# A change to a kernel

A Trainium2 kernel in raw Bass. Each change is traced through the code before it is run; then its result is given, and at the end why.

## The inputs

From the reference program:

~~~python
kernel_name = 'mk_flamingo_gated_d1_seqx_r8_f0e491'
~~~

The reference program's inputs, by name, type and shape:

~~~text
x: float32 [4, 256, 256]
ctx_512: float32 [4, 256, 64]
g_xattn: float32 [1]
g_ffn: float32 [1]
L0_xattn_q_norm_w: float32 [256]
L0_xattn_k_norm_w: float32 [64]
L0_xattn_w_out: float32 [256, 256]
L0_ffn_wq: float32 [256, 2048]
L0_ffn_bq: float32 [2048]
L0_ffn_wk: float32 [256, 2048]
L0_ffn_bk: float32 [2048]
L0_ffn_wv: float32 [256, 2048]
L0_ffn_bv: float32 [2048]
L0_ffn_wo: float32 [2048, 256]
L0_ffn_bo: float32 [256]
L0_ffn_ln1_w: float32 [256]
L0_ffn_ln1_b: float32 [256]
L0_ffn_ln2_w: float32 [256]
L0_ffn_ln2_b: float32 [256]
L0_ffn_w_gate: float32 [256, 4]
L0_ffn_we1: float32 [4, 256, 256]
L0_ffn_be1: float32 [4, 256]
L0_ffn_we2: float32 [4, 256, 256]
L0_ffn_be2: float32 [4, 256]
~~~

## The kernel

This version passes the check below. Parts that the changes do not touch are left out, as marked.

~~~python
from contextlib import ExitStack
import numpy as np
import concourse.bass as bass
from concourse import mybir
F32 = mybir.dt.float32
F32R = mybir.dt.float32r
BF16 = mybir.dt.bfloat16
I32 = mybir.dt.int32
ALU = mybir.AluOpType
ACT = mybir.ActivationFunctionType
AX = mybir.AxisListType
P = 128
B, S, D = 4, 256, 256
NT = B * S // P
KT = D // P
XH, XG, XD = 16, 4, 16
XS = 8
XP = 12
VP, VZ = 128, 96
H, HD = 16, 128
NP = H // 2
U = 2 * B
NU = NP * U
LEAD = 6
E, I, IT = 4, 256, 2
NE = E * IT
WE_CUT = (KT * E * I + NE * D) // NP
BIG = 1e30
EPS = 1e-5
RSQRT_SEED = 1597463007.0
C_ID, C_MASK, C_XCOS, C_XSIN, C_RCOSQ, C_RSINQ, C_RCOSK, C_RSINK, C_TIE = 0, 128, 384, 416, 448, 704, 960, 1216, 1472
C_END = 1488
B_BQ, B_BK, B_L1W, B_L1B, B_L2W, B_L2B, B_BE1, B_END = 0, 16, 32, 34, 36, 38, 40, 48
R_QW, R_KW, R_BO, R_GX, R_GF, R_END = 0, 256, 320, 576, 577, 578
W_Q, W_K, W_V = 0, 1, 2
def build_kernel(nc, x, ctx_in, cst, cols, rows, bv, wqkv, wo, w_out_t, w_gate, be2, we, out):
    with ExitStack() as stack:
        def sb(name, shape, dt=F32):
            return stack.enter_context(nc.sbuf_tensor(name, shape, dt))
        def ps(name, shape=(P, 512), dt=F32):
            return stack.enter_context(nc.psum_tensor(name, list(shape), dt))
        def sem(name):
            return stack.enter_context(nc.semaphore(name))
# ... lines 44 to 54 left out
        hH = sb("hH", [P, KT, NT * P], F32R)
        hL = sb("hL", [P, KT, NT * P], F32R)
# ... lines 57 to 73 left out
        QT = room[:, 0:4 * NT * P].rearrange("p (c n) -> p c n", c=4)
        V = sb("V", [P, NT, 256])
# ... lines 76 to 78 left out
        PR = sb("PR", [P, 2, 512])
# ... lines 80 to 86 left out
        we1H = weH[:, 0:2048].rearrange("p (k n) -> p k n", k=KT)
        we1L = weL[:, 0:2048].rearrange("p (k n) -> p k n", k=KT)
        we2H = weH[:, 2048:4096].rearrange("p (e n) -> p e n", e=NE)
        we2L = weL[:, 2048:4096].rearrange("p (e n) -> p e n", e=NE)
        G = sb("G", [P, 2, 512])
        GH = o_parts[:, :, :].rearrange("p m (k n) -> p m k n", k=IT)
        GL = qk_parts[:, :, :].rearrange("p m (k n) -> p m k n", k=IT)
# ... lines 94 to 102 left out
        WC = sb("WC", [P, 2, 2, P])
        WS = sb("WS", [P, 2, 2, P])
        qf, qf2, qr = G[:, 0, 0:256], G[:, 0, 256:512], G[:, 1, 0:256]
        on = sb("on", [P, 2, D])
        onT = sb("onT", [P, KT, 2, P])
        nxm = sb("nxm", [P, 2, 4])
        rden = sb("rden", [P, 2, 2, 4])
        WKC = sb("WKC", [P, 2, 64])
        WKS = sb("WKS", [P, 2, 64])
# ... lines 112 to 114 left out
        nh = sb("nh", [P, 2, D])
        hT = sm[:, :, :].rearrange("p a n -> p (a n)")[:, 0:512].rearrange("p (k n) -> p k n", k=KT)
        bank = [ps(f"bank{n}") for n in range(8)]
        S_B = bank[0:2]
        PT_B = bank[2:4]
        O_B = bank[4:6]
        M_B = bank[6:8]
# ... lines 122 to 125 left out
        bf_ready dve_seq pool_seq ssk_done wtab_ready va_ready qn_ready q_parts qpack_ready kpack_ready
        m6_pe m7_pe m6_free m7_free s_pe s_max s_exp pt_pe pt_copy_act pt_copy_dve pv_pe oT_ready o_pe o_done tanh_done
        nh_ready yacc_init hT_ready hH_ready h_ready we_half we_ready
        wqk_ready wqk_half wqk_bias wv_ready wv_half wo_ready wo_half b_recip c_gmax c_gexp c_gdiff chunk_pe chunk_f chunk_cos chunk_sw rope_done
        b_s b_max b_exp b_norm b_pt b_ptcopy b_pv b_oH b_oL b_wo b_yadd v_pe v_ready
        c_nh c_tr c_hT c_hH c_h c_logit c_comb c_combT_pe c_combT c_be c_init c_mid c_gelu c_gH c_gL c_exp_pe c_acc c_fin"""
        s = {n: sem(n) for n in names.split()}
        def wait(eng, name, value):
            eng.wait_ge(s[name], value)
# ... lines 135 to 137 left out
        def piece(k):
            g, j = divmod(k, 3)
            return (g, 0, [4 * g + n for n in range(4)]) if j == 0 else (g, 1, [4 * g + 2 * (j - 1) + n for n in range(2)])
        M6, M7 = [("Q", 0, 0, 0), ("Q", 0, 0, 1)], [("K", b) for b in range(B)]
        for b in range(B):
            M6 += [("Q", b, 1, 0), ("Q", b, 1, 1)] + ([("OT", b - 1)] if b else [])
            M6 += [("Q", b + 1, 0, 0), ("Q", b + 1, 0, 1)] if b + 1 < B else []
            M7 += [("PJ", b), ("NT", b)]
        M6 += [("OT", B - 1)]
        m6 = {e: n for n, e in enumerate(M6)}
        m7 = {e: n for n, e in enumerate(M7)}
        NPX = XP * B
        def copied_by_act(p):
            return p % 3 != 0
        def copier(p):
            by_act = [copied_by_act(n) for n in range(p + 1)]
            return ("pt_copy_act", sum(by_act)) if by_act[p] else ("pt_copy_dve", p + 1 - sum(by_act))
        def steps(eng, step, peeled=1):
            for j in range(U):
                step(0, j)
            with eng.Fori(1, NP - peeled) as i:
                for j in range(U):
                    step(i, j)
            for i in range(NP - peeled, NP):
                for j in range(U):
                    step(i, j)
            for j in range(4):
                step(NP, j)
        def unit(i, j, lag):
            if not isinstance(i, int):
                return True
            return 0 <= U * i + j - lag < NU
        def chunk_at(j):
            return (j + LEAD) % 4, (j + LEAD) // 4 % 2
        def v_event(i, j):
            return j % 2 == 1 and (not isinstance(i, int) or (i < NP and B * i + (j + 3) // 2 < B * NP))
        def pt_copy(eng, p):
            eng.wait_ge(s["pt_pe"], p + 1)
            if p >= 2:
                eng.wait_ge(s["pv_pe"], p - 1)
            copy = eng.tensor_copy if eng is nc.vector else eng.copy
            copy(PTs[:, p % 2, :], PT_B[p % 2][:, :]).then_inc(s[copier(p)[0]], 1)
        h2T = qk_room[:, :, :].rearrange("p a n -> p (a n)").rearrange("p (k n) -> p k n", k=KT)
        second_nh = (nh, on)
        def output_bank(m):
            return bank[5 if isinstance(m, int) and m == NU // 2 - 1 else 7]
        def out_bank(m, hf):
            return bank[(6, 2)[m % 2] + hf]
        bank_bf = [bank[n][:, :].bitcast(BF16) for n in (6, 7)]
        block = stack.enter_context(nc.Block())
        @block.sync
        def _(sp):
            for b in range(B):
                sp.dma_start(x_sb[:, 2 * b:2 * b + 2, :], x_v[:, 2 * b:2 * b + 2, :]).then_inc(s[f"d_x{b}"], 16)
                if b == 0:
                    sp.dma_start(cst_sb[:, 0:C_RCOSQ], cst[:, 0:C_RCOSQ]).then_inc(s["d_cst"], 16)
            sp.dma_start(cols_sb[:, :], cols).then_inc(s["d_cols"], 16)
# ... lines 195 to 207 left out
            def swap(n, q):
                sp.wait_ge(s["chunk_f"], n + 1)
                sp.dma_start(qk_sw[0:64, q, :], qk_f[64:128, q, :]).then_inc(s[f"d_sw{q}"], 16)
                sp.dma_start(qk_sw[64:128, q, :], qk_f[0:64, q, :]).then_inc(s[f"d_sw{q}"], 16)
            for n in range(LEAD):
                swap(n, n % 2)
            def step(i, j):
                if unit(i, j, -LEAD):
                    swap(U * i + j + LEAD, j % 2)
            steps(sp, step)
            for b in range(B):
# ... lines 219 to 222 left out
        def _(pool):
            seq = [0]
            def link(ins):
                seq[0] += 1
                ins.then_inc(s["pool_seq"], 1)
                pool.wait_ge(s["pool_seq"], seq[0])
# ... lines 229 to 232 left out
            for t in range(2):
                def table(col, heads):
                    return cst_sb[:, col + t * XD:col + (t + 1) * XD].unsqueeze(1).to_broadcast([P, heads, XD])
                w = rows_sb[:, R_KW:R_KW + 64].rearrange("p (h d) -> p h d", d=XD)
                c, sn = table(C_XCOS, 4), table(C_XSIN, 4)
# ... lines 238 to 275 left out
            def low_qk(c, p):
                r, k = divmod(c, 2)
                col = B_BQ + 16 * k + 2 * p + r
                pool.tensor_copy(qk_bias[:, c:c + 1], cols_sb[:, bass.ds(col, 1)]).then_inc(s["wqk_bias"], 1)
                pool.wait_ge(s["wqk_half"], 4 * p + c + 1)
                pool.tensor_tensor(wqkL[:, c], stg[:, k, :, r * HD:(r + 1) * HD], wqkH[:, c].bitcast(F32),
                                   ALU.subtract).then_inc(s["wqk_ready"], 1)
            def low_v(p):
                pool.wait_ge(s["wv_half"], p + 1)
                pool.tensor_tensor(wvL[:, :, :], stg[:, W_V, :, :], wvH[:, :, :].bitcast(F32), ALU.subtract).then_inc(s["wv_ready"], 1)
            def low_o(p):
                pool.wait_ge(s["wo_half"], p + 1)
                pool.tensor_tensor(woL[:, :, :], stgo[:, :, :], woH[:, :, :].bitcast(F32), ALU.subtract).then_inc(s["wo_ready"], 1)
# ... lines 289 to 312 left out
            def hidden_low(b):
                pool.wait_ge(s["hH_ready"], b + 1)
                cut = slice(256 * b, 256 * (b + 1))
                pool.tensor_tensor(hL[:, :, cut], hT[:, :, :], hH[:, :, cut].bitcast(F32), ALU.subtract).then_inc(s["h_ready"], 1)
                pool.wait_ge(s["nh_ready"], b + 1)
                y = yacc[:, 2 * b:2 * b + 2, :]
                pool.tensor_tensor(y, y, rows_sb[:, R_BO:R_BO + D].unsqueeze(1).to_broadcast([P, 2, D]), ALU.add).then_inc(s["yacc_init"], 1)
            def rope_sin(sw_count, q, k):
                pool.wait_ge(s[f"d_sw{q}"], sw_count)
                col = C_RSINK if k else C_RSINQ
                v = qk_sw[:, q, :].rearrange("p (b t) -> p b t", b=2)
                pool.tensor_tensor(v, v, cst_sb[:, col:col + 256].unsqueeze(1).to_broadcast([P, 2, 256]), ALU.mult).then_inc(s["chunk_sw"], 1)
# ... lines 325 to 331 left out
            def step(i, j):
                more = not (isinstance(i, int) and i >= NP - 1)
                if more and j < 4:
                    low_qk(j, i + 1)
                if j == 3 and not (isinstance(i, int) and (i == 0 or i >= NP)):
                    low_o(i)
                if more and j == 4:
                    low_v(i + 1)
                if j == 7 and not (isinstance(i, int) and i >= NP):
                    pool.wait_ge(s["we_half"], i + 1)
                    cut = bass.ds(WE_CUT * i, WE_CUT)
                    pool.tensor_tensor(weL[:, cut], stge[:, :], weH[:, cut].bitcast(F32), ALU.subtract).then_inc(s["we_ready"], 1)
                if unit(i, j, -LEAD):
                    rope_sin(32 * (4 * i + (j + LEAD) // 2 + 1), j % 2, j % 2)
            steps(pool, step)
            def hidden_low2(b):
                pool.wait_ge(s["c_hH"], b + 1)
                cut = slice(256 * b, 256 * (b + 1))
                pool.tensor_tensor(hL[:, :, cut], h2T[:, :, cut], hH[:, :, cut].bitcast(F32), ALU.subtract).then_inc(s["c_h"], 1)
            def middle_low(n):
                pool.wait_ge(s["c_gH"], n + 1)
                pool.tensor_tensor(GL[:, (n // 2) % 2, n % 2, :], G[:, n % 2, :], GH[:, (n // 2) % 2, n % 2, :].bitcast(F32),
                                   ALU.subtract).then_inc(s["c_gL"], 1)
# ... lines 355 to 361 left out
        def _(act):
# ... lines 363 to 370 left out
            def q_evac(b, X, t):
                n = m6["Q", b, X, t]
                act.wait_ge(s["m6_pe"], n + 1)
                act.activation(qT[:, X, t, :, :].rearrange("p h n -> p (h n)"), bank_bf[0][:, :], ACT.Copy).then_inc(s["m6_free"], 1)
            def o_evac(b):
                act.wait_ge(s["m6_pe"], m6["OT", b] + 1)
                act.activation(onT[:, :, :, :].rearrange("p k t n -> p (k t n)"), bank[6][:, :], ACT.Copy).then_inc(s["m6_free"], 1)
            def h_high(b):
                act.wait_ge(s["hT_ready"], b + 1)
                act.activation(hH[:, :, 256 * b:256 * (b + 1)], hT[:, :, :], ACT.Copy).then_inc(s["hH_ready"], 1)
            def oT_evac(m):
                act.wait_ge(s["pv_pe"], 3 * m + 3)
                if m >= 2:
                    act.wait_ge(s["o_pe"], m - 1)
                act.activation(oT[:, m % 2, :], bank[4][:, 0:256], ACT.Copy).then_inc(s["oT_ready"], 1)
# ... lines 386 to 416 left out
            def chunk_out(n, q, c, guard):
                act.wait_ge(s["chunk_pe"], n + 1)
                if guard:
                    act.wait_ge(s["rope_done"], n - 1)
                act.activation(qk_f[:, q, :], O_B[q][:, :], ACT.Identity, bias=qk_bias[:, c:c + 1]).then_inc(s["chunk_f"], 1)
# ... lines 422 to 426 left out
            def step(i, j):
                T = U * i + j
                q = j % 2
                more = not (isinstance(i, int) and i >= NP - 1)
                if unit(i, j, 0):
                    act.wait_ge(s["b_max"], T + 1)
                    if unit(i, j, 2):
                        act.wait_ge(s["b_pt"], T - 1)
                    for t in range(2):
                        a, e = ((0, P), (P, 3 * P))[t]
                        ins = act.activation(PR[:, q, a:e], sm[:, q, a:e], ACT.Exp, bias=nm[:, q, t:t + 1], scale=-1.0,
                                             accum_out=rs[:, q, t:t + 1])
                        ins.then_inc(s["b_exp"], 1)
                if unit(i, j, -LEAD):
                    if 2 <= j < 6:
                        act.wait_ge(s["wqk_bias"], 4 * (i + 1) + j - 2 + 1)
                    chunk_out(T + LEAD, q, chunk_at(j)[0], True)
                if unit(i, j, 1):
                    act.wait_ge(s["b_pt"], T)
                    if unit(i, j, 3):
                        act.wait_ge(s["b_pv"], T - 2)
                    act.activation(PTs[:, 1 - q, 0:384], bank[2][:, 0:384], ACT.Copy).then_inc(s["b_ptcopy"], 1)
                if unit(i, j, 2):
                    act.wait_ge(s["b_pv"], T - 1)
                    if unit(i, j, 6):
                        act.wait_ge(s["b_wo"], 4 * i + (j - 2) // 2 - 1)
                    act.activation(oH[:, ((j - 2) // 2) % 2, q, :], bank[3][:, 0:256], ACT.Copy).then_inc(s["b_oH"], 1)
                if more and j < 4:
                    if j == 0:
                        act.wait_ge(s["d_wqkv"], 16 * (i + 2))
                    r, k = divmod(j, 2)
                    act.activation(wqkH[:, j], stg[:, k, :, r * HD:(r + 1) * HD], ACT.Copy).then_inc(s["wqk_half"], 1)
                if j == 3 and not (isinstance(i, int) and (i == 0 or i >= NP)):
                    act.wait_ge(s["d_wo"], 16 * (i + 1))
                    act.wait_ge(s["b_wo"], 4 * i)
                    act.activation(woH[:, :, :], stgo[:, :, :], ACT.Copy).then_inc(s["wo_half"], 1)
                if more and j == 4:
                    act.wait_ge(s["v_pe"], 4 * i + 4)
                    act.activation(wvH[:, :, :], stg[:, W_V, :, :], ACT.Copy).then_inc(s["wv_half"], 1)
                if j == 0 and not (isinstance(i, int) and (i == 0 or i >= NP)):
                    act.wait_ge(s["we_ready"], i)
                    act.dma_start(stge[:, :], we[bass.ds(i, 1)].rearrange("a p n -> (a p) n")).then_inc(s["d_we"], 16)
                if j == 5 and not (isinstance(i, int) and (i == 0 or i >= NP - 1)):
                    act.wait_ge(s["wo_ready"], i + 1)
                    act.dma_start(stgo[:, :, :], wo[bass.ds(i + 1, 1)].rearrange("a p w n -> (a p) w n")).then_inc(s["d_wo"], 16)
                if j == 6 and not (isinstance(i, int) and i >= NP):
                    act.wait_ge(s["d_we"], 16 * (i + 1))
                    act.activation(weH[:, bass.ds(WE_CUT * i, WE_CUT)], stge[:, :], ACT.Copy).then_inc(s["we_half"], 1)
                if j == 6 and not (isinstance(i, int) and i >= NP - 2):
                    act.wait_ge(s["wqk_ready"], 4 * (i + 2))
                    act.wait_ge(s["wv_ready"], i + 2)
                    act.dma_start(stg[:, :, :, :], wqkv[bass.ds(i + 2, 1)].rearrange("a p w k n -> (a p) w k n")).then_inc(s["d_wqkv"], 16)
            steps(act, step, 2)
            def hidden_high2(b):
                act.wait_ge(s["c_hT"], b + 1)
                act.activation(hH[:, :, 256 * b:256 * (b + 1)], h2T[:, :, 256 * b:256 * (b + 1)], ACT.Copy).then_inc(s["c_hH"], 1)
            hidden_high2(0)
            hidden_high2(1)
            act.wait_ge(s["b_wo"], NU // 2)
            for n in range(2 * NE):
                if n in (2, 4):
# ... lines 488 to 493 left out
                c, m = divmod(n, NE)
                act.wait_ge(s["c_mid"], n + 1)
                if n >= 2:
                    act.wait_ge(s["c_gL"], n - 1)
# ... lines 498 to 504 left out
        def _(dve):
            seq = [0]
            def link(ins):
                seq[0] += 1
                ins.then_inc(s["dve_seq"], 1)
                dve.wait_ge(s["dve_seq"], seq[0])
            def rsqrt_seed(v, y, t):
                link(dve.tensor_scalar(t.bitcast(I32), v.bitcast(I32), 1, None, ALU.logical_shift_right))
                link(dve.tensor_scalar(y.bitcast(I32), t.bitcast(I32), -1.0, RSQRT_SEED, ALU.mult, ALU.add))
            def rsqrt_step(v, y, t):
                link(dve.scalar_tensor_tensor(t, y, -0.5, y, ALU.mult, ALU.mult))
                link(dve.tensor_tensor(t, t, v, ALU.mult))
                link(dve.scalar_tensor_tensor(y, t, 1.5, y, ALU.add, ALU.mult))
            def rsqrt(v, y, t):
                rsqrt_seed(v, y, t)
                for _ in range(3):
                    rsqrt_step(v, y, t)
# ... lines 522 to 524 left out
            SM = lambda a, n: small[:, a:a + n]
            q_scale = lambda n: 32 + n if n < 2 else 54 + n
            def stats(first, last):
                for t in range(first, last):
                    if t % 2 == 0:
                        dve.wait_ge(s[f"d_x{t // 2}"], 16)
                    ins = dve.bn_stats(bnst[:, t, :], x_sb[:, t, :])
                link(ins)
                for t in range(first, last):
                    ins = dve.bn_aggr(mv[:, t, :], bnst[:, t, :])
                link(ins)
# ... lines 536 to 540 left out
            def norm_q(b):
                if b:
                    dve.wait_ge(s["q_parts"], 2 * b)
                for t in range(2):
                    n = 2 * b + t
                    ins = dve.tensor_scalar(qn[:, t, :], x_sb[:, n, :], mv[:, n, 0:1], small[:, q_scale(n):q_scale(n) + 1], ALU.subtract, ALU.mult)
                ins.then_inc(s["qn_ready"], 1)
# ... lines 548 to 570 left out
            def pack(b, X):
                dve.wait_ge(s["q_parts"], 2 * b + X + 1)
                v = qpack[:, X, :, :, :, :].rearrange("p t h s d -> p (t h) s d")
                dve.tensor_copy(v[:, :, 1, :], v[:, :, 0, :])
                dve.tensor_copy(v[:, :, 2, :], v[:, :, 0, :])
                dve.tensor_copy(v[:, :, 4, :], v[:, :, 3, :])
                dve.tensor_copy(v[:, :, 5, :], v[:, :, 3, :])
                dve.tensor_copy(v[:, :, 7, :], v[:, :, 6, :]).then_inc(s["qpack_ready"], 1)
            def k_out(b):
                dve.wait_ge(s["m7_pe"], m7["K", b] + 1)
                dve.tensor_copy(kT[:, b, :, :].rearrange("p g n -> p (g n)"), bank_bf[1][:, :]).then_inc(s["m7_free"], 1)
            k_out(0)
            pack(0, 0)
# ... lines 584 to 591 left out
            def norm_out(m):
                b, g = divmod(m, XG)
                dve.wait_ge(s["o_pe"], m + 1)
                if g == 0 and b:
                    dve.wait_ge(s["m6_pe"], m6["OT", b - 1] + 1)
                o = bank[5][:, 0:256].rearrange("p (t h d) -> p t h d", t=2, h=4)
                r = rden[:, m % 2, :, :]
                dve.reciprocal(r.unsqueeze(3), o[:, :, :, XD:XD + 1]).then_inc(s["o_done"], 1)
                dve.wait_ge(s["o_done"], 2 * m + 1)
                ins = dve.tensor_tensor(on[:, :, 64 * g:64 * (g + 1)].rearrange("p t (h d) -> p t h d", d=XD), o[:, :, :, 0:XD],
                                        r.unsqueeze(3).to_broadcast([P, 2, 4, XD]), ALU.mult)
                ins.then_inc(s["o_done"], 1)
            def residual(b, phase):
                v, y, w = SM(112, 4), SM(116, 4), SM(120, 4)
                xb = x_sb[:, 2 * b:2 * b + 2, :]
                if phase == 0:
                    dve.wait_ge(s["m7_pe"], m7["PJ", b] + 1)
                    dve.wait_ge(s["tanh_done"], 1)
                    ins = dve.scalar_tensor_tensor(xb.rearrange("p t n -> p (t n)"), bank[7][:, :], small[:, 96:97],
                                                   xb.rearrange("p t n -> p (t n)"), ALU.mult, ALU.add)
                    ins.then_inc(s["m7_free"], 1)
                if phase == 1:
                    dve.wait_ge(s["m7_free"], m7["PJ", b] + 1)
                    for t in range(2):
                        ins = dve.bn_stats(bnst[:, t, :], x_sb[:, 2 * b + t, :])
                    link(ins)
                    for t in range(2):
                        ins = dve.bn_aggr(mv[:, 2 * b + t, :], bnst[:, t, :])
                    link(ins)
                if phase == 2:
                    dve.tensor_scalar(v[:, 0:2], mv[:, 2 * b:2 * b + 2, 1], EPS, None, ALU.add)
                    link(dve.tensor_scalar(v[:, 2:4], mv[:, 2 * b:2 * b + 2, 1], 1.0 + EPS, EPS * EPS, ALU.mult, ALU.add))
                    rsqrt_seed(v, y, w)
                if 3 <= phase <= 5:
                    rsqrt_step(v, y, w)
                if phase == 5:
                    for t in range(2):
                        n = 2 * b + t
                        ins = dve.tensor_scalar(yacc[:, n, :], x_sb[:, n, :], mv[:, n, 0:1], y[:, t:t + 1], ALU.subtract, ALU.mult)
                    if b:
                        dve.wait_ge(s["m7_pe"], m7["NT", b - 1] + 1)
                    for t in range(2):
                        n = 2 * b + t
                        ins = dve.tensor_scalar(nh[:, t, :], x_sb[:, n, :], mv[:, n, 0:1], y[:, 2 + t:3 + t], ALU.subtract, ALU.mult)
                    ins.then_inc(s["nh_ready"], 1)
            def affine(b, dst, bank_n, w, bias):
                for k in range(KT):
                    ins = dve.tensor_scalar(dst[:, k, :], bank[bank_n][:, 256 * k:256 * (k + 1)], cols_sb[:, w + k:w + k + 1],
                                            cols_sb[:, bias + k:bias + k + 1], ALU.mult, ALU.add)
                return ins
            def hidden_t(b):
                dve.wait_ge(s["m7_pe"], m7["NT", b] + 1)
                if b == 0:
                    dve.wait_ge(s["d_cols"], 16)
                else:
                    dve.wait_ge(s["h_ready"], b)
                ins = affine(b, hT, 7, B_L1W, B_L1B)
                ins.then_inc(s["m7_free"], 1)
                dve.wait_ge(s["m7_free"], m7["NT", b] + 1)
                dve.memset(small[:, 110:111], 0.0).then_inc(s["hT_ready"], 1)
            for p in range(NPX):
                b, k = divmod(p, XP)
                g, t, heads = piece(k)
                dve.wait_ge(s["s_pe"], p + 1)
                if p >= 2:
                    dve.wait_ge(s["s_exp"], p - 1)
                dve.tensor_reduce(nxm[:, p % 2, 0:len(heads)], S_B[p % 2][:, :].rearrange("p (h n) -> p h n", h=len(heads)),
                                  AX.X, ALU.max, negate=True).then_inc(s["s_max"], 1)
                if p >= 2 and not copied_by_act(p - 2):
                    pt_copy(dve, p - 2)
                if p == 0:
# ... lines 663 to 677 left out
            for p in range(NPX - 2, NPX):
                if not copied_by_act(p):
                    pt_copy(dve, p)
            norm_out(NPX // 3 - 2)
            hidden_t(B - 2)
            norm_out(NPX // 3 - 1)
            def rope_cos(n, q, c, cols_):
                dve.wait_ge(s["chunk_f"], n + 1)
                col = C_RCOSK if c % 2 else C_RCOSQ
                dve.tensor_tensor(QT[:, c, cols_].rearrange("p (b t) -> p b t", b=2), qk_f[:, q, :].rearrange("p (b t) -> p b t", b=2),
                                  cst_sb[:, col:col + 256].unsqueeze(1).to_broadcast([P, 2, 256]), ALU.mult).then_inc(s["chunk_cos"], 1)
            def rope_add(n, q, c, cols_):
                dve.wait_ge(s["chunk_sw"], n + 1)
                dve.wait_ge(s["chunk_cos"], n + 1)
                dve.tensor_tensor(QT[:, c, cols_], QT[:, c, cols_], qk_sw[:, q, :], ALU.add).then_inc(s["rope_done"], 1)
            def v_out(m, b, p):
                dve.wait_ge(s["v_pe"], m + 1)
                bias = bv_sb[:, bass.ds(256 * p, 256)].unsqueeze(1).to_broadcast([P, 2, 256])
                dve.tensor_tensor(V[:, 2 * b:2 * b + 2, :], bank[6][:, :].rearrange("p (t n) -> p t n", t=2), bias, ALU.add).then_inc(s["v_ready"], 1)
            groups = (slice(0, 512), slice(512, 1024))
            dve.wait_ge(s["d_bv"], 16)
            dve.wait_ge(s["d_rope"], 16)
            residual(B - 1, 0)
            residual(B - 1, 1)
            rope_cos(0, 0, 0, groups[0])
            v_out(0, 0, 0)
            for phase in (2, 3, 4, 5):
                residual(B - 1, phase)
            rope_cos(1, 1, 1, groups[0])
            rope_add(0, 0, 0, groups[0])
            hidden_t(B - 1)
            rope_add(1, 1, 1, groups[0])
            rope_cos(2, 0, 2, groups[0])
            v_out(1, 1, 0)
            rope_add(2, 0, 2, groups[0])
            rope_cos(3, 1, 3, groups[0])
            rope_add(3, 1, 3, groups[0])
            for n in range(4, LEAD):
                rope_cos(n, n % 2, n % 4, groups[1])
            dve.wait_ge(s["h_ready"], B)
            dve.wait_ge(s["yacc_init"], B)
            def second_norm(b, phase, batches=1):
                n = 2 * batches
                v, y, w = SM(100, n), SM(104, n), SM(108, n)
                if phase == 0:
                    dve.wait_ge(s["b_yadd"], NU // 2 - B + b + batches)
                    for t in range(n):
                        ins = dve.bn_stats(bnst[:, t, :], yacc[:, 2 * b + t, :])
                    link(ins)
                    for t in range(n):
                        ins = dve.bn_aggr(mv[:, 2 * b + t, :], bnst[:, t, :])
                    link(ins)
                if phase == 1:
                    link(dve.tensor_scalar(v, mv[:, 2 * b:2 * b + n, 1], EPS, None, ALU.add))
                    rsqrt_seed(v, y, w)
                if 2 <= phase <= 4:
                    rsqrt_step(v, y, w)
                if phase == 5:
                    for t in range(n):
                        if b + t // 2 >= 2 and t % 2 == 0:
                            dve.wait_ge(s["c_tr"], b + t // 2 - 1)
                        ins = dve.tensor_scalar(second_nh[(b + t // 2) % 2][:, t % 2, :], yacc[:, 2 * b + t, :], mv[:, 2 * b + t, 0:1],
                                                y[:, t:t + 1], ALU.subtract, ALU.mult)
                        if t % 2:
                            ins.then_inc(s["c_nh"], 1)
            def second_t(b):
                dve.wait_ge(s["c_tr"], b + 1)
                affine(b, h2T[:, :, 256 * b:256 * (b + 1)], 4, B_L2W, B_L2B).then_inc(s["c_hT"], 1)
            def o_low(T, j):
                dve.wait_ge(s["b_oH"], T - 1)
                h = oH[:, ((j - 2) // 2) % 2, j % 2, :]
                dve.tensor_tensor(oL[:, ((j - 2) // 2) % 2, j % 2, :], bank[3][:, 0:256], h.bitcast(F32), ALU.subtract).then_inc(s["b_oL"], 1)
            extra = {61: [(0, 0), (0, 1)], 62: [(0, 2), (0, 3)], 63: [(0, 4), (0, 5)],
                     64: [(1, 0), (1, 1)], 65: [(0, -1), (1, 2), (1, 3), (1, 4), (1, 5)], 66: [(1, -1)]}
            def step(i, j):
                T = U * i + j
                q = j % 2
                if unit(i, j, 0):
                    dve.wait_ge(s["b_s"], T + 1)
                    if unit(i, j, 2):
                        dve.wait_ge(s["b_exp"], 2 * (T - 1))
                    dve.memset(small[:, 111:112], 0.0)
                    dve.tensor_tensor_reduce(sm[:, q, 0:P], S_B[q][:, 0:P], cst_sb[:, C_MASK + P:C_MASK + 256], 1.0, 3e38,
                                             ALU.add, ALU.min, nm[:, q, 0:1])
                    dve.tensor_tensor_reduce(sm[:, q, P:3 * P], S_B[q][:, P:3 * P], cst_sb[:, C_MASK:C_MASK + 256], 1.0, 3e38,
                                             ALU.add, ALU.min, nm[:, q, 1:2]).then_inc(s["b_max"], 1)
                if unit(i, j, -4):
                    rope_add(T + 4, q, j % 4, groups[(j + 4) // 4 % 2])
                last = isinstance(i, int) and i == NP
                if unit(i, j, 2) and last:
                    o_low(T, j)
                if last:
                    for b, phase in extra.get(T, []):
                        second_t(b) if phase < 0 else second_norm(b, phase)
                m = (j + 2) // 2
                if j % 2 == 0 and (not isinstance(i, int) or (T > 0 and B * i + m < B * NP)):
                    v_out(B * i + m, m % B, i + m // B)
                if j % 2 == 1 and unit(i, j, 5):
                    m = (j - 5) // 2
                    dve.wait_ge(s["b_wo"], B * i + m + 1)
                    b = m % B
                    y = yacc[:, 2 * b:2 * b + 2, :].rearrange("p t n -> p (t n)")
                    dve.tensor_tensor(y, y, output_bank(B * i + m)[:, :], ALU.add).then_inc(s["b_yadd"], 1)
                if unit(i, j, 0):
                    dve.wait_ge(s["b_exp"], 2 * (T + 1))
                    dve.reciprocal(rs[:, q, :], rs[:, q, :]).then_inc(s["b_recip"], 1)
                    dve.wait_ge(s["b_recip"], T + 1)
                    dve.tensor_scalar(PR[:, q, 0:P], PR[:, q, 0:P], rs[:, q, 0:1], None, ALU.mult)
                    dve.tensor_scalar(PR[:, q, P:3 * P], PR[:, q, P:3 * P], rs[:, q, 1:2], None, ALU.mult).then_inc(s["b_norm"], 1)
                if unit(i, j, -LEAD):
                    c, g = chunk_at(j)
                    rope_cos(T + LEAD, q, c, groups[g])
                if unit(i, j, 2) and not last:
                    o_low(T, j)
                for b, phase in extra.get(T, []) if isinstance(i, int) and not last else []:
                    second_t(b) if phase < 0 else second_norm(b, phase)
            steps(dve, step)
# ... lines 795 to 819 left out
            link(dve.tensor_reduce(rank, gate[:, 120:248].rearrange("p (n f) -> p n f", f=E), AX.X, ALU.add))
            first, second = gate[:, 120:152], gate[:, 152:184]
            dve.tensor_scalar(first, rank, 0.0, None, ALU.is_equal)
            link(dve.tensor_scalar(second, rank, 1.0, None, ALU.is_equal))
            dve.tensor_tensor(Gt(184, 32), first, Gt(64, 32), ALU.mult)
            link(dve.tensor_tensor(Gt(216, 32), second, Gt(64, 32), ALU.mult))
            dve.tensor_reduce(Gt(376, 8), V3(184), AX.X, ALU.add)
# ... lines 827 to 861 left out
        def _(pe):
# ... lines 863 to 865 left out
            def k_turn(b):
                if b:
                    pe.wait_ge(s["m7_free"], b)
                for g in range(XG):
                    for t in range(2):
                        ins = pe.transpose(bank_bf[1][:, (2 * g + t) * P:(2 * g + t + 1) * P],
                                           kpack[:, (2 * b + t) * XG + g, :, :].rearrange("p s d -> p (s d)"), ident_bf)
                ins.then_inc(s["m7_pe"], 1)
            def q_turn(b, X, t):
                n = m6["Q", b, X, t]
                pe.wait_ge(s["qpack_ready"], 2 * b + X + 1)
                if n:
                    pe.wait_ge(s["m6_free"], n)
                for h in range(8):
                    ins = pe.transpose(bank_bf[0][:, h * P:(h + 1) * P], qpack[:, X, t, h, :, :].rearrange("p s d -> p (s d)"), ident_bf)
                ins.then_inc(s["m6_pe"], 1)
            def out_turn(b):
                n = m6["OT", b]
                pe.wait_ge(s["o_done"], 2 * XG * (b + 1))
                pe.wait_ge(s["m6_free"], n)
                for k in range(KT):
                    for t in range(2):
                        ins = pe.transpose(bank[6][:, (2 * k + t) * P:(2 * k + t + 1) * P], on[:, t, k * P:(k + 1) * P], ident)
                ins.then_inc(s["m6_pe"], 1)
            def out_project(b):
                n = m7["PJ", b]
                pe.wait_ge(s["m6_free"], m6["OT", b] + 1)
                pe.wait_ge(s["m7_free"], n)
                if b == 0:
                    pe.wait_ge(s["d_wout"], 16)
                for t in range(2):
                    for k in range(KT):
                        ins = pe.matmul(bank[7][:, 256 * t:256 * (t + 1)], onT[:, k, t, :], w_out_sb[:, k, :], start=(k == 0), stop=(k == 1))
                ins.then_inc(s["m7_pe"], 1)
            def norm_turn(b):
                n = m7["NT", b]
                pe.wait_ge(s["nh_ready"], b + 1)
                pe.wait_ge(s["m7_free"], n)
                for k in range(KT):
                    for t in range(2):
                        ins = pe.transpose(bank[7][:, (2 * k + t) * P:(2 * k + t + 1) * P], nh[:, t, k * P:(k + 1) * P], ident)
                ins.then_inc(s["m7_pe"], 1)
            def x_scores(p):
# ... lines 909 to 912 left out
                if k == 0:
                    pe.wait_ge(s["m7_free"], b + 1)
                if p >= 2:
                    pe.wait_ge(s["s_exp"], p - 1)
# ... lines 917 to 920 left out
            def x_turn(p):
                pe.wait_ge(s["s_exp"], p + 1)
                if p >= 2:
                    pe.wait_ge(s[copier(p - 2)[0]], copier(p - 2)[1])
                for n in range(4):
                    ins = pe.transpose(PT_B[p % 2][:, n * P:(n + 1) * P], PR[:, p % 2, n * P:(n + 1) * P], ident)
                ins.then_inc(s["pt_pe"], 1)
# ... lines 928 to 943 left out
            def o_turn(m):
                pe.wait_ge(s["oT_ready"], m + 1)
                if m:
                    pe.wait_ge(s["o_done"], 2 * m)
                for t in range(2):
                    ins = pe.transpose(bank[5][:, t * P:(t + 1) * P], oT[:, m % 2, t * P:(t + 1) * P], ident)
                ins.then_inc(s["o_pe"], 1)
# ... lines 951 to 956 left out
            for p in range(NPX + 3):
                b, k = divmod(p, XP)
                if p < NPX:
                    x_scores(p)
# ... lines 961 to 974 left out
                if p >= 3:
                    x_values(p - 3)
            def three(outp, pairs):
                n = 3 * len(pairs)
                m = 0
                for (aH, aL), (bH, bL) in pairs:
                    for l, r in ((aH, bL), (aL, bH), (aH, bH)):
                        ins = pe.matmul(outp, l, r, start=(m == 0), stop=(m == n - 1))
                        m += 1
                return ins
            def project_qk(n, q, c, g, guard):
                if guard:
                    pe.wait_ge(s["chunk_f"], n - 1)
                cut = slice(512 * g, 512 * (g + 1))
                three(O_B[q][:, :], [((wqkH[:, c, k, :], wqkL[:, c, k, :]), (hH[:, k, cut], hL[:, k, cut])) for k in range(KT)]).then_inc(s["chunk_pe"], 1)
            def project_v(m, b, guard):
                if guard:
                    pe.wait_ge(s["v_ready"], m)
                for t in range(2):
                    cut = slice((2 * b + t) * P, (2 * b + t + 1) * P)
                    ins = three(bank[6][:, 256 * t:256 * (t + 1)], [((hH[:, k, cut], hL[:, k, cut]), (wvH[:, k, :], wvL[:, k, :])) for k in range(KT)])
                ins.then_inc(s["v_pe"], 1)
            pe.wait_ge(s["h_ready"], 2)
            pe.wait_ge(s["wqk_ready"], 4)
            pe.wait_ge(s["oT_ready"], NPX // 3)
            project_qk(0, 0, 0, 0, False)
            o_turn(NPX // 3 - 1)
            out_turn(B - 1)
            project_qk(1, 1, 1, 0, False)
            out_project(B - 1)
            pe.wait_ge(s["wv_ready"], 1)
            pe.wait_ge(s["m6_free"], len(M6))
            project_v(0, 0, False)
            project_qk(2, 0, 2, 0, True)
            project_v(1, 1, True)
            project_qk(3, 1, 3, 0, True)
            norm_turn(B - 1)
            pe.wait_ge(s["m7_free"], len(M7))
            pe.wait_ge(s["h_ready"], B)
            for n in range(4, LEAD):
                project_qk(n, n % 2, n % 4, 1, True)
            def scores(i, j):
                T = U * i + j
                b, r = j // 2, j % 2
                pe.wait_ge(s["rope_done"], U * i + 4 * (j // 4) + 2 * r + 2)
                if unit(i, j, 2):
                    pe.wait_ge(s["b_max"], T - 1)
                kt_ = QT[:, 2 * r + 1, 256 * b:256 * (b + 1)]
                pe.matmul(S_B[j % 2][:, 0:P], QT[:, 2 * r, 256 * b:256 * b + P], kt_[:, 0:P], start=True, stop=True)
                pe.matmul(S_B[j % 2][:, P:3 * P], QT[:, 2 * r, 256 * b + P:256 * (b + 1)], kt_, start=True, stop=True).then_inc(s["b_s"], 1)
            def step(i, j):
                T = U * i + j
                q = j % 2
                early = isinstance(i, int) and T > NU - LEAD
                if unit(i, j, 0) and not early:
                    scores(i, j)
                if isinstance(i, int) and NU - LEAD <= T < NU - 1:
                    scores(*divmod(T + 1, U))
                if unit(i, j, -LEAD):
                    if 2 <= j < 6:
                        pe.wait_ge(s["wqk_ready"], 4 * (i + 1) + j - 2 + 1)
                    c, g = chunk_at(j)
                    project_qk(T + LEAD, q, c, g, True)
                if unit(i, j, 1):
                    pe.wait_ge(s["b_norm"], T)
                    if unit(i, j, 2):
                        pe.wait_ge(s["b_ptcopy"], T - 1)
                    for n in range(3):
                        ins = pe.transpose(bank[2][:, n * P:(n + 1) * P], PR[:, 1 - q, n * P:(n + 1) * P], ident)
                    ins.then_inc(s["b_pt"], 1)
                if unit(i, j, 2):
                    u = (j - 2) % U
                    b, r = u // 2, u % 2
                    pe.wait_ge(s["b_ptcopy"], T - 1)
                    pe.wait_ge(s["v_ready"], 4 * i + (j - 2) // 2 + 1)
                    if unit(i, j, 3):
                        pe.wait_ge(s["b_oL"], T - 2)
                    pe.matmul(bank[3][:, 0:256], V[:, 2 * b, r * HD:(r + 1) * HD], PTs[:, q, 0:256], start=True, stop=False)
                    pe.matmul(bank[3][:, P:256], V[:, 2 * b + 1, r * HD:(r + 1) * HD], PTs[:, q, 256:384], start=False, stop=True).then_inc(s["b_pv"], 1)
                if v_event(i, j):
                    m = (j + 3) // 2
                    pe.wait_ge(s["wv_ready"], i + m // B + 1)
                    project_v(B * i + m, m % B, True)
                if j % 2 == 0 and unit(i, j, 4):
                    mo = (j - 4) // 2
                    pe.wait_ge(s["b_oL"], 8 * i + 2 * mo + 2)
                    pe.wait_ge(s["wo_ready"], i + mo // 4 + 1)
                    if not (isinstance(i, int) and (i == 0 and mo == 0 or B * i + mo == NU // 2 - 1)):
                        pe.wait_ge(s["b_yadd"], 4 * i + mo)
                    for t in range(2):
                        ins = three(output_bank(B * i + mo)[:, 256 * t:256 * (t + 1)],
                                    [((oH[:, mo % 2, r, t * P:(t + 1) * P], oL[:, mo % 2, r, t * P:(t + 1) * P]), (woH[:, r, :], woL[:, r, :])) for r in range(2)])
                    ins.then_inc(s["b_wo"], 1)
            def second_turn(b):
                pe.wait_ge(s["c_nh"], b + 1)
                if b:
                    pe.wait_ge(s["c_hT"], b)
                for k in range(KT):
                    for t in range(2):
                        ins = pe.transpose(bank[4][:, (2 * k + t) * P:(2 * k + t + 1) * P], second_nh[b % 2][:, t, k * P:(k + 1) * P], ident)
                ins.then_inc(s["c_tr"], 1)
            def step_and_turns(i, j):
                step(i, j)
                if isinstance(i, int) and i == NP and j in (1, 3):
                    second_turn(j // 2)
            steps(pe, step_and_turns)
            def middle(n):
                c, m = divmod(n, NE)
                if n >= 2:
                    pe.wait_ge(s["c_gelu"], n - 1)
                if m == 0:
                    pe.wait_ge(s["c_h"], 2 * c + 2)
                cut = slice(512 * c, 512 * (c + 1))
                three(bank[n % 2][:, :], [((we1H[:, k, m * P:(m + 1) * P], we1L[:, k, m * P:(m + 1) * P]), (hH[:, k, cut], hL[:, k, cut])) for k in range(KT)]).then_inc(s["c_mid"], 1)
            def expert_out(m):
                c, e = divmod(m, E)
                pe.wait_ge(s["c_gL"], 2 * m + 2)
                if m < 2:
                    pe.wait_ge(s["b_yadd"], NU // 2)
                for hf in range(2):
                    if m >= 2:
                        pe.wait_ge(s["c_acc"], 2 * (m - 2) + hf + 1)
                    for t in range(2):
                        cut = slice((2 * hf + t) * P, (2 * hf + t + 1) * P)
                        ins = three(out_bank(m, hf)[:, 256 * t:256 * (t + 1)],
                                    [((GH[:, m % 2, k, cut], GL[:, m % 2, k, cut]), (we2H[:, 2 * e + k, :], we2L[:, 2 * e + k, :])) for k in range(IT)])
                    ins.then_inc(s["c_exp_pe"], 1)
            pe.wait_ge(s["we_ready"], NP)
            middle(0)
            middle(1)
            second_turn(2)
            middle(2)
            second_turn(3)
            middle(3)
            expert_out(0)
            pe.wait_ge(s["c_hT"], B)
            pe.wait_ge(s["d_small"], 32)
            for n in range(NT):
                for k in range(KT):
                    ins = pe.matmul(bank[5][:, E * n:E * (n + 1)], h2T[:, k, n * P:(n + 1) * P], w_gate_sb[:, k, :], start=(k == 0), stop=(k == 1))
            ins.then_inc(s["c_logit"], 1)
            expert_out(1)
            middle(4)
            middle(5)
            pe.wait_ge(s["c_comb"], 1)
            for n in range(NT):
                ins = pe.transpose(bank[4 + n // 4][0:E, (n % 4) * P:(n % 4 + 1) * P], gate[:, E * n:E * (n + 1)], ident)
            ins.then_inc(s["c_combT_pe"], 1)
            middle(6)
            pe.wait_ge(s["c_combT"], 1)
            for b in range(B):
                if b >= 2:
                    pe.wait_ge(s["c_init"], b - 1)
                for t in range(2):
                    ins = pe.matmul(bank[4 + b % 2][:, 256 * t:256 * (t + 1)], combT[:, 2 * b + t, :], be2_sb[:, :], start=True, stop=True)
                ins.then_inc(s["c_be"], 1)
            for n in range(7, 2 * NE):
                middle(n)
                if n % 2:
                    expert_out((n - 3) // 2)
            expert_out(2 * E - 1)
def constants():
# ... lines 1137 to 1141 left out
    def angles(width):
        inv = f(1.0) / f(10000.0) ** (np.arange(0, width, 2, dtype=f) / f(width))
        a = np.arange(S, dtype=f)[:, None] * inv[None, :].astype(f)
        return np.cos(a).astype(f), np.sin(a).astype(f)
    co, si = angles(XD)
    for t in range(2):
# ... lines 1148 to 1156 left out
    c[:, C_TIE:C_TIE + 16] = np.tril(np.ones((E, E), f), -1).reshape(1, 16)
    return c
def kernel(**inputs):
    import concourse.bacc as bacc
# ... lines 1161 to 1163 left out
    def kxn(m, n):
        return m.reshape(n, P, *m.shape[1:]).swapaxes(0, 1)
    def col(v):
        return v.reshape(-1, P).T
    def pairs(m):
        return m.reshape(KT, P, NP, 256).transpose(2, 1, 0, 3)
    c = constants()
    arrays = {
# ... lines 1172 to 1188 left out
    for name, v in arrays.items():
        args.append(nc.dram_tensor(name, v.shape, mybir.dt.from_np(v.dtype), kind="ExternalInput").ap())
    args.append(nc.dram_tensor("out_y", (B, S, D), F32, kind="ExternalOutput").ap())
# ... lines 1192 to 1195 left out
~~~

## The check

Each version is built for the chip and then run in the instruction-level simulator with its race detector on. The run must end, and the outputs must be finite and agree with the reference within bounds. A version can fail by a data race, a semaphore race, a deadlock, NaN or inf, wrong values, a read of memory that it has not written, or a refusal by the build. The simulator fills memory that was never written with NaN and refuses most reads of bytes that still belong to an earlier tile. The race detector takes semaphore waits and drains, with what follows from them, as order. Queue order serves between TensorE's matmuls and transposes, except in the row-tile case below; on another engine it does not order a compute instruction's write after an earlier compute instruction's read, whatever the distance. It also counts as data races, when nothing orders them, two engines on one PSUM bank and 32-partition quadrant, reads included; two matmuls from different row tiles of one tiling mode into one bank and quadrant; and two Pool instructions in which different Q7 cores both read or both write the same 16 partitions, the cores being counted from each operand's start partition. A wait on an engine's compute instruction covers its earlier compute instructions. Most reads of SBUF or PSUM bytes last written under another tensor's name are refused, padding included.

## Change 1, to the kernel above

~~~diff
--- before.py
+++ after.py
@@ -170,7 +170,7 @@
         def chunk_at(j):
             return (j + LEAD) % 4, (j + LEAD) // 4 % 2
         def v_event(i, j):
-            return j % 2 == 1 and (not isinstance(i, int) or (i < NP and B * i + (j + 3) // 2 < B * NP))
+            return j % 2 == 1 and (not isinstance(i, int) or (i < NP and 2 < B * i + (j + 3) // 2 < B * NP))
         def pt_copy(eng, p):
             eng.wait_ge(s["pt_pe"], p + 1)
             if p >= 2:
@@ -704,12 +704,13 @@
             for phase in (2, 3, 4, 5):
                 residual(B - 1, phase)
             rope_cos(1, 1, 1, groups[0])
+            v_out(1, 1, 0)
             rope_add(0, 0, 0, groups[0])
             hidden_t(B - 1)
             rope_add(1, 1, 1, groups[0])
             rope_cos(2, 0, 2, groups[0])
-            v_out(1, 1, 0)
             rope_add(2, 0, 2, groups[0])
+            v_out(2, 2, 0)
             rope_cos(3, 1, 3, groups[0])
             rope_add(3, 1, 3, groups[0])
             for n in range(4, LEAD):
@@ -770,7 +771,7 @@
                     for b, phase in extra.get(T, []):
                         second_t(b) if phase < 0 else second_norm(b, phase)
                 m = (j + 2) // 2
-                if j % 2 == 0 and (not isinstance(i, int) or (T > 0 and B * i + m < B * NP)):
+                if j % 2 == 0 and (not isinstance(i, int) or (2 < B * i + m < B * NP)):
                     v_out(B * i + m, m % B, i + m // B)
                 if j % 2 == 1 and unit(i, j, 5):
                     m = (j - 5) // 2
@@ -1009,10 +1010,6 @@
             project_v(1, 1, True)
             project_qk(3, 1, 3, 0, True)
             norm_turn(B - 1)
-            pe.wait_ge(s["m7_free"], len(M7))
-            pe.wait_ge(s["h_ready"], B)
-            for n in range(4, LEAD):
-                project_qk(n, n % 2, n % 4, 1, True)
             def scores(i, j):
                 T = U * i + j
                 b, r = j // 2, j % 2
@@ -1022,10 +1019,17 @@
                 kt_ = QT[:, 2 * r + 1, 256 * b:256 * (b + 1)]
                 pe.matmul(S_B[j % 2][:, 0:P], QT[:, 2 * r, 256 * b:256 * b + P], kt_[:, 0:P], start=True, stop=True)
                 pe.matmul(S_B[j % 2][:, P:3 * P], QT[:, 2 * r, 256 * b + P:256 * (b + 1)], kt_, start=True, stop=True).then_inc(s["b_s"], 1)
+            pe.wait_ge(s["h_ready"], 3)
+            project_v(2, 2, True)
+            scores(0, 0)
+            pe.wait_ge(s["m7_free"], len(M7))
+            pe.wait_ge(s["h_ready"], B)
+            for n in range(4, LEAD):
+                project_qk(n, n % 2, n % 4, 1, True)
             def step(i, j):
                 T = U * i + j
                 q = j % 2
-                early = isinstance(i, int) and T > NU - LEAD
+                early = isinstance(i, int) and (T == 0 or T > NU - LEAD)
                 if unit(i, j, 0) and not early:
                     scores(i, j)
                 if isinstance(i, int) and NU - LEAD <= T < NU - 1:
@@ -1078,14 +1082,17 @@
                 if isinstance(i, int) and i == NP and j in (1, 3):
                     second_turn(j // 2)
             steps(pe, step_and_turns)
+            def middle_part(n, first, size):
+                c, m = divmod(n, NE)
+                cut = slice(512 * c + first, 512 * c + first + size)
+                return three(bank[n % 2][:, first:first + size],
+                             [((we1H[:, k, m * P:(m + 1) * P], we1L[:, k, m * P:(m + 1) * P]), (hH[:, k, cut], hL[:, k, cut])) for k in range(KT)])
             def middle(n):
-                c, m = divmod(n, NE)
                 if n >= 2:
                     pe.wait_ge(s["c_gelu"], n - 1)
-                if m == 0:
-                    pe.wait_ge(s["c_h"], 2 * c + 2)
-                cut = slice(512 * c, 512 * (c + 1))
-                three(bank[n % 2][:, :], [((we1H[:, k, m * P:(m + 1) * P], we1L[:, k, m * P:(m + 1) * P]), (hH[:, k, cut], hL[:, k, cut])) for k in range(KT)]).then_inc(s["c_mid"], 1)
+                if n == NE:
+                    pe.wait_ge(s["c_h"], B)
+                middle_part(n, 0, 512).then_inc(s["c_mid"], 1)
             def expert_out(m):
                 c, e = divmod(m, E)
                 pe.wait_ge(s["c_gL"], 2 * m + 2)
@@ -1100,8 +1107,12 @@
                                     [((GH[:, m % 2, k, cut], GL[:, m % 2, k, cut]), (we2H[:, 2 * e + k, :], we2L[:, 2 * e + k, :])) for k in range(IT)])
                     ins.then_inc(s["c_exp_pe"], 1)
             pe.wait_ge(s["we_ready"], NP)
-            middle(0)
-            middle(1)
+            for b in range(2):
+                pe.wait_ge(s["c_h"], b + 1)
+                for n in range(2):
+                    ins = middle_part(n, 256 * b, 256)
+                    if b:
+                        ins.then_inc(s["c_mid"], 1)
             second_turn(2)
             middle(2)
             second_turn(3)
~~~

### Trace

1. Hunks in order.
 - `v_event` gains `2 <` (drops m=2 from the PE steps).
 - DVE prologue: `v_out(1, 1, 0)` moves ahead of `rope_add(0...)`, and `v_out(2, 2, 0)` is added after `rope_add(2...)` (bank 6, V, `v_pe`, `v_ready`).
 - DVE `step`: the `v_out` condition becomes `2 < B*i+m`.
 - PE prologue: `project_v(2, 2, True)` and `scores(0, 0)` are placed before the `m7_free`/`h_ready` B waits and `project_qk(4)`, `(5)` (banks 6, 0).
 - `early` also covers T == 0.
 - `middle_part` is new; `middle` waits `c_h` only at n == NE; middles 0 and 1 are built in 256-column halves (banks 0, 1, `c_h`, `c_mid`).

2. V event counts. With i=0, j=1 gives m=2 (dropped), j=3 gives m=3 (kept), j=5 gives 4, j=7 gives 5. With i=1, j=1 gives m=6, so the sequence runs on. At i=7 (NP=8), j=1 gives 30, j=3 gives 31, and j=5 gives 32, which is cut. The prologue supplies 0, 1, 2. On DVE, i=0 has j=0 m=1 and j=2 m=2 dropped, j=4 m=3 and j=6 m=4 kept; then i=1, j=0 gives m=5. Each of the 32 events therefore occurs once per side, in rising order, so `v_pe` m+1 and `v_ready` m name the intended increments.

3. Bank 6. `project_v(2)` waits `v_ready` 2, which the moved `v_out(1)` raises after reading `bank[6]`. `v_out(2)` waits `v_pe` 3. `project_v(3)` at step (0,3) waits `v_ready` 3, raised by `v_out(2)`. No PE write overlaps a DVE read in that bank.

4. Operands of `project_v(2)`: hH and hL columns of batch 2. The new `pe.wait_ge(s["h_ready"], 3)` covers `hidden_low(2)`, which itself waited `hH_ready` 3. wvH and wvL are covered by `wv_ready` 1, awaited earlier. ACT rewrites wvH only after `v_pe` 4, and that count includes this event.

5. Does the earlier `v_out(1)` close a cycle? It waits `v_pe` 2. PE reaches `project_v(1)` after `project_qk(2)`, guard `chunk_f` 1, and `v_ready` 1, raised by `v_out(0)`, which precedes it on DVE. `rope_cos(1)` in front already required `chunk_f` 2. Nothing in this chain needs `rope_add(0)`: the ACT guard `rope_done` n-1 first matters for chunk 2, while `project_qk(3)` needs only `chunk_f` 2. The ACT prologue order is in lines left out, but `rope_cos(1)`, ahead of `hidden_t(3)` in both versions, already fixes chunks 0 and 1 as reachable before `hT_ready` 4. No cycle shows.

6. `hidden_t(B - 1)` waits `m7_pe` for NT 3. PE issues `norm_turn(3)` after `project_qk(3)`; its `nh_ready` 4 comes from `residual` phase 5, which DVE runs before `v_out(1)`. `norm_turn` stays ahead of the new PE waits, so `project_v(2)` and `scores(0,0)` cannot hold it back.

7. `scores(0, 0)`. T=0, b=0, r=0: it waits `rope_done` 0+0+0+2 = 2, meaning `rope_add(0)` and `rope_add(1)`. Can these finish without `project_qk(4)`? `rope_add(1)` needs `chunk_sw` 2, hence a Pool `rope_sin` on chunk 1, hence `swap(1, 1)`, hence `chunk_f` 2. On DVE it follows `hidden_t(3)`, closed in step 6. If Pool puts `hidden_low(3)` first (its order there is left out), that needs hT and hH of batch 3, also free of chunk 4. So the wait is met.

8. Next, `v_out(2)` sits behind `rope_add(2)`. That needs chunk 2: `project_qk(2)` is issued, and `chunk_out(2)` needs `rope_done` 1. `v_pe` 3 comes from a PE instruction issued before `scores(0,0)`. `rope_cos(3)` behind it needs chunk 3, with `rope_done` 2. PE then passes `h_ready` 4 and `chunk_f` 3 into `project_qk(4)`. The order is acyclic.

9. Memory of `scores(0,0)`. It reads QT components 0 and 1, columns 0:256; both were written before `rope_done` 2. Concurrent DVE writes go to components 2 and 3, or to columns 512:1024 for chunks 4 and 5. It writes bank 0; the earlier users of that bank are the cross-attention scores. `x_turn` waits `s_exp` p+1, so PE has seen the last ACT reads, and the second score piece of each bank repeats this. The DVE reductions raise `s_max` before; the printed ACT lines do not show that wait, but `oT_ready` 16 leads PE through the whole chain, and the `norm_out` results reach PE through `o_done` 32 in `out_turn(3)`. DVE issues every `tensor_reduce` before the final `norm_out`, and a wait on an engine's compute instruction covers its earlier compute instructions. That closes bank 0.

10. Is the score for T=0 issued twice? `early` is true at T == 0 in the peeled trip, and symbolic i is never early, so T=1 still runs in its step and `b_s` stays at T+1. Bank 0 is written again at T=2 after `b_max` 1. DVE touches sm, shared with hT, only after its own unchanged `h_ready` B wait.

11. Waits removed in front of `scores(0,0)`: `m7_free`, `h_ready` B and `chunk_f` 4. None guards bank 0 or QT. Bank 7 is next written by the output product at step (0,4), still after `m7_free` len(M7).

12. Middles 0 and 1. At b=0: `c_h` 1, columns 0:256 into banks 0 and 1. At b=1: `c_h` 2, columns 256:512 into the same banks, each raising `c_mid`, to 1 and then 2. Does the second `start=True` spoil the first half? The Trainium skill's PSUM page says such a matmul clears the written-bits of the bank but not the data; the first group is complete and nothing is added to it later, so its values stand.

13. ACT reads bank n only at `c_mid` n+1, after both halves. Meanwhile ACT may write hH 256:512 while PE reads 0:256: disjoint columns. `hidden_low2(b)` raises `c_h` after hL, having waited `c_hH`, so each half sees both parts. Banks 0 and 1 are free of DVE, since PE waited `b_norm` 64 in the last steps.

14. `middle(8)` waits `c_h` 4, equal to the old 2·1+2. Middles 2 to 7 follow the `c_h` 2 wait on the PE queue. Operands keep dtype and shape rules at 256 columns, the width that `project_v` uses already.

15. Forecast: no printed line leads to a fault. The riskiest new access is `scores(0, 0)` before the batch-3 waits, closed by `rope_done` 2 for QT and by `o_done` 32 for bank 0. The residual doubt is the left-out ACT and Pool prologue order. The version should pass.

Verdict before the run: it passes the check (chance of passing: 90 in 100).

### Result

The version passed the check.

## Why change 1 passed

A near version failed with a data race:

~~~text
RaceCondition: Single-core race (core 0)
READ(hL) without proper synchronization with prior op WRITE(hL) which is Pool instruction #138, but this READ is only synchronized with Pool instructions through #136.
Prior Instruction I-397 :  PL TensorTensor wait:S[hH_ready]>=3 out=[dt.float32r@hL_set+512:[[2048, 128], [1024, 2], [1, 256]]] in=[dt.float32@sm_set:[[768, 128], [1, 512]], dt.float32@hH_set+512:[[2048, 128], [1024, 2], [1, 256]]] op=AluOpType.subtract  update:S[h_ready]++1
[cut]
~~~

From that version to this one:

~~~diff
--- before.py
+++ after.py
@@ -1020,4 +1020,5 @@
                 pe.matmul(S_B[j % 2][:, 0:P], QT[:, 2 * r, 256 * b:256 * b + P], kt_[:, 0:P], start=True, stop=True)
                 pe.matmul(S_B[j % 2][:, P:3 * P], QT[:, 2 * r, 256 * b + P:256 * (b + 1)], kt_, start=True, stop=True).then_inc(s["b_s"], 1)
+            pe.wait_ge(s["h_ready"], 3)
             project_v(2, 2, True)
             scores(0, 0)
~~~

The most exposed new access is `project_v(2, 2, True)`, moved ahead of `pe.wait_ge(s["h_ready"], B)`. It reads hH and hL at columns 512:768, which `hidden_low(2)` completes on Pool. Earlier on PE the explicit wait is only `h_ready` 2, and `project_qk(0)` to `(3)` read columns 0:512, so they needed no more.

The added `pe.wait_ge(s["h_ready"], 3)` closes the gap. The near version lacks exactly that line. Its message names the write to `hL_set+512` that waits `hH_ready` 3, which is the subtraction in `hidden_low(2)`. The read is ordered only through Pool instruction #136, likely the batch-1 subtraction behind `h_ready` 2. The part of the message shown does not name the reader; in the printed PE code only `project_v(2)` reads those columns of hL before the `h_ready` B wait.

Other waits do not supply the order. `project_v(2)` waits `v_ready` 2, but `v_out(1)` now precedes `hidden_t(B - 1)`, where DVE waits `h_ready` 3, so that semaphore no longer carries it.

In the kernel before the change, batch 2 was first read by projection after the `h_ready` B wait. The deciding rule comes from the check's race detector and its message: a cross-engine read needs a semaphore wait reaching the write. The skill's architecture page likewise says engines synchronize only through semaphores.

On a chip. No chip run of this version is shown, and a pass in the simulator leaves that open.

The trace in hindsight. The forecast was right. Step 4 decided it: it matched columns of batch 2 with `pe.wait_ge(s["h_ready"], 3)` and `hidden_low(2)`, the pair the near version broke. Step 15 instead ranked `scores(0, 0)` as the riskiest access; the near run shows `project_v(2)` was at least as exposed. 

Steps 5 and 7 rested partly on the left-out ACT and Pool prologue, and step 9 on unprinted parts of the cross-attention code. The pass settles the open doubt about a circular wait there, for the simulator. It also shows no race reported for the early score or for the split first two middle products.

To carry over. When a product is moved ahead of a wait for all batches, match the columns it reads with the producer's count and require a wait on its own engine that reaches that count, directly or through another engine's semaphore. Check too whether a reordered instruction on another engine used to carry that order through its semaphore.
